# A change to a kernel

A Trainium2 kernel in raw Bass. Each change is traced through the code before it is run; then its result is given, and at the end why.

## The inputs

From the reference program:

~~~python
kernel_name = 'mk_gps_d2_gnn_r8_6b84e8'
~~~

The reference program's inputs, by name, type and shape:

~~~text
x: float32 [1250, 768]
src: int32 [20000]
dst: int32 [20000]
L0_gnn_W: float32 [64, 64]
L0_gnn_attn_l: float32 [1, 12, 64]
L0_gnn_attn_r: float32 [1, 12, 64]
L0_gnn_W_res: float32 [64, 64]
L0_mix_w_qkv: float32 [768, 2304]
L0_mix_w_proj: float32 [768, 768]
L0_mix_b_proj: float32 [768]
L0_ffn_router_w: float32 [8, 768]
L0_ffn_router_b: float32 [8]
L0_ffn_expert_w: float32 [8, 768, 768]
L0_ffn_expert_b: float32 [8, 768]
L1_gnn_W1: float32 [768, 768]
L1_gnn_b1: float32 [768]
L1_gnn_W2: float32 [768, 768]
L1_gnn_b2: float32 [768]
L1_mix_w_qkv: float32 [768, 2304]
L1_mix_w_proj: float32 [768, 768]
L1_mix_b_proj: float32 [768]
L1_ffn_Wg: float32 [8, 768]
L1_ffn_bg: float32 [8]
L1_ffn_W1: float32 [8, 768, 384]
L1_ffn_b1: float32 [8, 384]
L1_ffn_W2: float32 [8, 384, 768]
L1_ffn_b2: float32 [8, 768]
~~~

## The kernel

This version passes the check below. Parts that the changes do not touch are left out, as marked.

~~~python
import concourse.bass as bass
from concourse import mybir
F32 = mybir.dt.float32
FR = mybir.dt.float32r
BF16 = mybir.dt.bfloat16
F16 = mybir.dt.float16
I32 = mybir.dt.int32
U32 = mybir.dt.uint32
ALU = mybir.AluOpType
ACT = mybir.ActivationFunctionType
AX = mybir.AxisListType
P = 128
N = 1250
NT, T = 10, 125
C = 768
KC = C // P
E = 20000
ET = E // T
H, D = 12, 64
NP = H // 2
DW = D + 1
AR = 44
NE = 8
FH = 384
KT = NT * 2
ET_MAX = (2 * N + NE * (P - 1)) // P
ET_MAX += ET_MAX % 2
# ... lines 28 to 34 stand in the diff
LN_EPS = 1e-5
SLOPE = 0.2
TINY = 1e-37
# ... lines 38 to 45 stand in the diff
class Jobs:
    def __init__(self):
        self.owner, self.at = [], {}
    def add(self, name, owners):
        self.at[name] = len(self.owner)
        self.owner += owners
    def filled(self, m):
        return sum(o is not None for o in self.owner[:m + 1])
    def emptied(self, who, m):
        return sum(o == who for o in self.owner[:m + 1])
def plan_jobs():
# ... lines 57 to 81 left out
            j.add(f"proj0_{t - 1}", [v] * 2)
# ... lines 83 to 90 stand in the diff
            for c in range(len(QC)):
                j.add(f"lnt2_{2 * c}", [a] * 2)
                j.add(f"lnt2_{2 * c + 1}", [a] * 2)
# ... lines 94 to 106 stand in the diff
    J = plan_jobs()
    cursor = [(nc.sbuf_base + 63) // 32 * 32]
    def sb(name, shape, dt=F32):
        n = 1
        for s in shape[1:]:
            n *= s
        n *= 2 if dt in (BF16, F16) else 4
        t = nc.alloc_sbuf_tensor_at(name, shape, dt, offset=cursor[0])
        cursor[0] += (n + 31) // 32 * 32
        return t[:]
    PS = nc.alloc_psum_tensor("PS", [P, 8, 512], F32)[:]
    X = sb("X", [T, NT, C])
    xt_base = cursor[0]
    XT = sb("XT", [P, KC, N])
    at_base = cursor[0]
    AT = sb("AT", [T, NT, N], FR)
    ident = sb("ident", [P, P])
    ones = sb("ones", [P, P])
    onesr = sb("onesr", [P, P], FR)
    stats = sb("stats", [T, NT, 12])
    mv = sb("mv", [T, NT, 2])
    std = sb("std", [T, NT])
    rstd = sb("rstd", [T, NT])
# ... lines 130 to 136 left out
    io128 = sb("io128", [T, P], BF16)
# ... lines 138 to 143 stand in the diff
    XN = sb("XN", [T, XNB, C])
    cursor[0] = top - XNB * C * 4
    ARW = sb("ARW", [AR, N])
    cursor[0] = top - XNB * C * 4
# ... lines 148 to 152 left out
    cursor[0] = top - XNB * C * 4 - 8192
# ... lines 154 to 164 left out
    cursor[0] = base
# ... lines 166 to 171 left out
    cursor[0] = small
    QT = sb("QT", [P, KC, N])
    cursor[0] = at_base
    KR = sb("KR", [T, NT, C])
    TQ = sb("TQ", [P, 2, 2, 418])
    BB = sb("BB", [T, C])
# ... lines 178 to 180 left out
    cursor[0] = base
    RBS1 = sb("RB_1", [T, 2, DMAX])
    cursor[0] = base
# ... lines 184 to 194 left out
    cursor[0] = top - XNB * C * 4 - 8192 - 3904
# ... lines 196 to 207 left out
    cursor[0] = base + 5024
    WR = sb("WR", [T, WSLOTS, 2, DMAX])
    RBS += [RBS1, sb("RB_2", [T, 2, DMAX])]
    N1 = sb("N1", [T, 4, P])
# ... lines 212 to 219 stand in the diff
    SELB = sb("SELB", [T, NT + 1, NE])
# ... lines 221 to 238 left out
    cursor[0] = xt_base
# ... lines 240 to 243 left out
    cursor[0] = at_base
# ... lines 245 to 249 left out
    cursor[0] = small
    QK = sb("QK", [P, KC, N])
    K2 = sb("K2", [P, 2, 418])
    JK = sb("JK", [P, 2, 418])
    yg_base = cursor[0]
    YG1 = sb("YG1", [T, YB[1], C])
    assert cursor[0] <= top - XNB * C * 4
    cursor[0] = yg_base
    BB1 = sb("BB1", [T, 2, C])
    assert cursor[0] <= top - XNB * C * 4
    cursor[0] = top - XNB * C * 4 - YB[3] * C * 4
# ... lines 261 to 263 left out
    cursor[0] = gt_base
# ... lines 265 to 268 left out
    assert cursor[0] <= gt_base + NT * 2 * H * 4
# ... lines 270 to 280 stand in the diff
    w_in = [sem("w_in0"), sem("w_in1")]
    consts = sem("consts")
    pe_filled, act_emptied, dve_emptied = sem("pe_filled"), sem("act_emptied"), sem("dve_emptied")
    ln_var, ln_std, xn_ready = sem("ln_var"), sem("ln_std"), sem("xn_ready")
    wide_ready, edge_f, ranged, table_ready = sem("wide_ready"), sem("edge_f"), sem("ranged"), sem("table_ready")
    oh_ready, oh_free, acc_done, arow_ready, tr_filled, tr_emptied = (sem(s) for s in (
        "oh_ready", "oh_free", "acc_done", "arow_ready", "tr_filled", "tr_emptied"))
    vz_ready, gmax_ready, arw_ready, r_exp, r_out, f_ready = (sem(s) for s in (
        "vz_ready", "gmax_ready", "arw_ready", "r_exp", "r_out", "f_ready"))
    wbd_ready, wbd_zero, iota_done = sem("wbd_ready"), sem("wbd_zero"), sem("iota_done")
    w_ready, w_left, acc_full, ut_ready, fin_pe, rdn_ready, n1_ready, fin_dve, pool_step = (sem(s) for s in (
        "w_ready", "w_left", "acc_full", "ut_ready", "fin_pe", "rdn_ready", "n1_ready", "fin_dve", "pool_step"))
    rb_in = [sem(f"rb_in{b}") for b in range(RSLOTS)]
    kexp, qexp, kvb_zero = sem("kexp"), sem("qexp"), sem("kvb_zero")
    gexp_in, gexp_out, gates_ready = sem("gexp_in"), sem("gexp_out"), sem("gates_ready")
    w_used, sum_step = sem("w_used"), sem("sum_step")
# ... lines 297 to 302 stand in the diff
    y_cleared = sem("y_cleared")
    stage_done = sem("stage_done")
    xn_out = [sem(f"xn_out{b}") for b in range(XNB)]
    sel_ready, ranked, tab_ready, y_all = sem("sel_ready"), sem("ranked"), sem("tab_ready"), sem("y_all")
    eb_in, experts_done = sem("eb_in"), sem("experts_done")
    yg_in = {L: [sem(f"yg_in{L}{b}") for b in range(YB[L])] for L in (1, 3)}
    xg_in, turned_n, xgt_ready, y_filled, y_free, ys_out, yg_used, hid_filled, hid_summed, hid_ready, ht_filled, \
        ht_ready = ({L: [sem(f"{n}{L}{b}") for b in range(2)] for L in (1, 3)} for n in (
# ... lines 311 to 318 left out
    def xn_stores(L, b):
        return 32 * (len(range(b, NT, XNB)) * (1 if L == 1 else 2))
# ... lines 321 to 336 left out
    U_EW, U_MIX1, U_GCN, U_FF = 4, 12, 16, 18
# ... lines 338 to 341 left out
    last = lambda name, n: J.at[name] + n - 1
# ... lines 343 to 346 left out
    def _(sp):
        sp.dma_start(EI[:, 0:2, :], src.rearrange("(a p e) -> p a e", a=2, p=80)).then_inc(e_in, 16)
        sp.dma_start(EI[:, 2:4, :], dst.rearrange("(a p e) -> p a e", a=2, p=80)).then_inc(e_in, 16)
        def x_group(g):
            t0, t1 = XGROUPS[g]
            xs = x[t0 * T:t1 * T, :].rearrange("(t p) c -> p t c", p=T)
# ... lines 353 to 369 left out
        def unit_left(u):
            sp.wait_ge(pe_filled, J.filled(used[u]))
# ... lines 372 to 381 left out
        load(1)
# ... lines 383 to 388 stand in the diff
            sp.dma_start(WBD[o:o + D, P + o:P + o + D], gWresT).then_inc(wbd_ready, 16)
# ... lines 390 to 397 left out
        for u, (c, p) in enumerate(UNITS):
# ... lines 399 to 401 left out
            if u >= RSLOTS:
                sp.wait_ge(w_ready, 20 * (u - RSLOTS + 1))
# ... lines 404 to 411 stand in the diff
        expert_loads(1, U_EW, U_MIX1)
        sp.wait_ge(experts_done, 1)
        load(U_MIX1)
        sp.wait_ge(pe_filled, J.filled(J.at["q1_0"]))
        load(U_MIX1 + 1)
        sp.wait_ge(stage_done, 2)
        sp.dma_start(BB1[:, 0, :], b2.partition_broadcast(T)).then_inc(mix_bias, 16)
        sp.dma_start(BB1[:, 1, :], bp1.partition_broadcast(T)).then_inc(mix_bias, 16)
# ... lines 420 to 422 left out
        sp.wait_ge(stage_done, 3)
        sp.dma_start(B1C, b1c).then_inc(misc_in, 16)
        unit_left(U_GCN)
        load(U_GCN + 1)
# ... lines 427 to 434 stand in the diff
        expert_loads(3, U_FF, len(units))
        for t in range(NT):
            sp.wait_ge(yg_used[3], summed(3, 2 * t + 1))
            sp.dma_start(out[t * T:t * T + PA, :], X[0:PA, t, :]).then_inc(stored, 16)
            sp.dma_start(out[t * T + PA:(t + 1) * T, :], X[PA:T, t, :]).then_inc(stored, 16)
        sp.wait_ge(stored, 32 * NT)
    @block.gpsimd
    def _(pool):
        nc.gpsimd.memset(ident, 0.0).then_inc(pool_step, 1)
# ... lines 444 to 451 left out
        nc.gpsimd.iota(gidx_i, pattern=[[T, 2], [T, NT]], base=0, channel_multiplier=0).then_inc(consts, 1)
# ... lines 453 to 458 stand in the diff
            pool.drain()
            nc.gpsimd.tensor_copy(IDX[:, b:b + 1], IDXF[:, b:b + 1])
            pool.drain()
            nc.gpsimd.indirect_dma_start(out=XG[:, b, :], out_offset=None, in_=xn_d,
                                         in_offset=bass.IndirectOffsetOnAxis(ap=IDX[:, b:b + 1], axis=0)
                                         ).then_inc(xg_in[L][b], 16)
        def gathers(L, k):
            ahead = 1 if L == 1 else 2
            pool.wait_ge(tab_ready, k)
            for b in range(XNB):
                pool.wait_ge(xn_out[b], xn_stores(L, b))
# ... lines 470 to 489 left out
    def _(pe):
        def begin(m):
            for k in range(m - 8, -1, -1):
                if k % 8 == m % 8 and J.owner[k]:
                    pe.wait_ge(act_emptied if J.owner[k] == "act" else dve_emptied, J.emptied(J.owner[k], k))
                    break
            return bank(m)
        def transpose_tile(L, t, m):
            pe.wait_ge(xn_ready, L * NT + t + 1)
            for b in range(2):
                ps = begin(m + b)
                for k in range(3):
# ... lines 502 to 513 stand in the diff
        def rows(m0, lhsT, w, t, halves=2, last_inc=None):
            for b in range(halves):
                ps = begin(m0 + b)
                for k in range(KC):
                    last = nc.tensor.matmul(ps[0:T, 0:HC], lhsT[:, k, t * T:(t + 1) * T], w[:, k, b * HC:(b + 1) * HC],
                                            start=(k == 0), stop=(k == KC - 1))
                last.then_inc(pe_filled, 1)
        def columns(m0, w, rhs):
            for q in range(KC):
                for c, (o, n) in enumerate(CH):
# ... lines 524 to 527 left out
                    last.then_inc(pe_filled, 1)
        pe.wait_ge(consts, 1)
        pe.wait_ge(edge_f, 1)
        ps = begin(0)
# ... lines 532 to 535 left out
        ps = begin(J.at["spans"])
# ... lines 537 to 541 left out
        ps = begin(J.at["rng"])
        nc.tensor.transpose(ps[0:1, 0:2 * NT], rng, ident[0:2 * NT, 0:2 * NT]).then_inc(pe_filled, 1)
        pe.wait_ge(gw_in, 48)
        ps = begin(J.at["attn_vec"])
# ... lines 546 to 569 left out
        ps = begin(J.at["att_max"])
# ... lines 571 to 663 left out
        def turned_unit(u):
# ... lines 665 to 667 left out
            if u:
                pe.wait_ge(fin_dve, u)
            for j in range(2):
                for i in range(nt):
                    nc.tensor.transpose(PS[0:T, 4 + j, i * DW:(i + 1) * DW], UT[:, u % 2, j, i * T:(i + 1) * T],
                                        ident[0:DW, 0:DW])
            for i in range(nt):
                t = t0 + i
# ... lines 676 to 681 stand in the diff
                k = u * NT + s
                for j in range(2):
                    if s == 0 and u >= 2:
                        pe.wait_ge(ut_ready, 2 * (u - 2) + j + 1)
                    pe.wait_ge(w_ready, 2 * k + j + 1)
# ... lines 687 to 690 left out
                if s < NT - 1:
# ... lines 692 to 708 stand in the diff
            n = NT * NE
            nc.tensor.matmul(ps[0:T, 0:n], before, SEL.rearrange("p t e -> p (t e)"), start=True, stop=False)
            nc.tensor.matmul(ps[0:T, 0:n], ones[0:T, 0:T], SELB[:, 0:NT, :].rearrange("p t e -> p (t e)"), start=False, stop=True)
            nc.tensor.matmul(ps[0:T, n:n + NE], ones[0:T, 0:T], SELB[:, NT, :], start=True, stop=True).then_inc(pe_filled, 1)
# ... lines 713 to 717 left out
            last.then_inc(pe_filled, 1)
            m = J.at[f"tokens{L}"]
            pe.wait_ge(act_emptied, J.emptied("act", m))
            pe.wait_ge(dve_emptied, J.emptied("dve", m))
# ... lines 722 to 734 left out
        def weights_of(L, n, u0):
            e = nc.tensor.value_load(TAB[0:1, 0, bass.ds(n, 1)], min_val=0, max_val=NE - 1)
            c = copies[u0]
# ... lines 738 to 744 stand in the diff
        def expert0(n, a):
# ... lines 746 to 765 left out
        for c, (o, n) in enumerate(QC):
# ... lines 767 to 769 left out
            pe.wait_ge(act_emptied, J.emptied("act", J.at[f"lnt2_{2 * c + 1}"] + 1))
            for q in range(KC):
                ps = begin(J.at[f"q1_{c}"] + q)
                for k in range(KC):
                    last = nc.tensor.matmul(ps[:, 0:n], w[:, k, q * P:(q + 1) * P], XT[:, k, o:o + n],
                                            start=(k == 0), stop=(k == KC - 1))
# ... lines 776 to 797 stand in the diff
        pe.wait_ge(hf_hi, 20)
        pe.wait_ge(hf_used, 20)
        for q in range(KC):
            for c, (o, n) in enumerate(CH):
# ... lines 802 to 806 left out
                last.then_inc(pe_filled, 1)
        w = weights(U_GCN + 1)
        pe.wait_ge(h1_ready, 18)
# ... lines 810 to 825 stand in the diff
        FC = FH // P
# ... lines 827 to 867 left out
    def _(act):
# ... lines 869 to 886 stand in the diff
        def turned_tile(L, t):
            for b in range(2):
                ps = full(J.at[f"lnt{L}_{t}"] + b)
                nc.scalar.activation(XT[:, 3 * b:3 * b + 3, t * T:(t + 1) * T],
                                     ps[:, 0:3 * T].rearrange("p (k n) -> p k n", k=3), ACT.Copy).then_inc(act_emptied, 1)
# ... lines 892 to 937 left out
        def empty_round(r):
# ... lines 939 to 946 left out
            else:
                w = min(4 * q + 4, NT) - 4 * q
                nc.scalar.activation(AT[:, 4 * q:4 * q + w, g * T:(g + 1) * T],
                                     ps[:, 0:w * T].rearrange("p (s n) -> p s n", s=w), ACT.Copy).then_inc(tr_emptied, 1)
        round_of = {key: r for r, key in enumerate(TRR)}
        act.wait_ge(iota_done, 1)
        nc.scalar.activation(F[:, :, :, D:D + 1], P2.unsqueeze(3), ACT.Copy).then_inc(f_ready, 1)
        for g in range(NT):
# ... lines 955 to 959 left out
            for c, (o, n) in enumerate(CH):
                nc.scalar.activation(AROW[:, g % 2, o:o + n], PS[0:T, 3 * (g % 2) + c, 0:n], ACT.Copy).then_inc(arow_ready, 1)
            if g >= 1:
                for q in range(3):
# ... lines 964 to 977 stand in the diff
            for j in range(2):
                for i in range(nt):
# ... lines 980 to 985 stand in the diff
        def columns_of(L, n, a):
# ... lines 987 to 990 left out
            for b in range(2):
                nc.scalar.activation(XGT[:, a, 3 * b:3 * b + 3, :], PS[:, b0 + b, 0:3 * P].rearrange("p (k n) -> p k n", k=3),
                                     ACT.Copy)
            nc.scalar.drain().then_inc(xgt_ready[L], 1)
# ... lines 995 to 1002 stand in the diff
        nc.scalar.drain().then_inc(y_free[1], 2)
# ... lines 1004 to 1012 left out
        def q1_column(c, q):
# ... lines 1014 to 1017 left out
            nc.scalar.drain().then_inc(act_emptied, 1)
# ... lines 1019 to 1028 left out
        for r in range(18):
# ... lines 1030 to 1035 left out
            nc.scalar.activation(JK[:, r % 2, 0:n], ps[:, 0:n], ACT.Copy, accum_out=SQK[:, 0, q, c:c + 1])
# ... lines 1037 to 1044 stand in the diff
                ps = full(J.at[name] + r)
                if 20 * k + r >= 2:
                    act.wait_ge(hf_used, 20 * k + r - 1)
# ... lines 1048 to 1054 stand in the diff
            q, c = r // 3, r % 3
            o, n = CH[c]
# ... lines 1057 to 1063 stand in the diff
        nc.scalar.drain().then_inc(y_free[3], 1)
# ... lines 1065 to 1071 left out
        def hidden_columns(n):
            act.wait_ge(ht_filled[3], n + 2)
            act.wait_ge(y_filled[3], n + 1)
            nc.scalar.activation(HT, PS[:, 4, 0:FH].rearrange("p (k n) -> p k n", k=FH // P), ACT.Copy).then_inc(ht_ready[3], 1)
# ... lines 1076 to 1086 left out
    def _(dve):
        def full(m):
# ... lines 1089 to 1113 stand in the diff
        V.memset(sel44, 0.0)
# ... lines 1115 to 1129 left out
        ps = full(0)
        V.tensor_copy(ES.rearrange("p a b -> p (a b)"), ps[0:T, 0:320]).then_inc(dve_emptied, 1)
# ... lines 1132 to 1151 left out
        ps = full(J.at["spans"])
# ... lines 1153 to 1155 left out
        ps = full(J.at["rng"])
# ... lines 1157 to 1174 left out
        V.tensor_tensor_scan(out=span[:, 4, :], data0=span[:, 3, :], data1=span[:, 5, :], initial=0.0, op0=ALU.add, op1=ALU.add)
# ... lines 1176 to 1180 left out
        ps = full(J.at["attn_vec"])
# ... lines 1182 to 1184 left out
        step = AR + 2
# ... lines 1186 to 1193 left out
        def spread_of(L, t):
            for b in range(2):
                V.bn_stats(stats[:, t, 6 * b:6 * b + 6], X[:, t, b * HC:(b + 1) * HC])
            V.drain()
            V.bn_aggr(mv[:, t, :], stats[:, t, :])
            V.drain()
            V.tensor_scalar(std[:, t:t + 1], mv[:, t, 1:2], LN_EPS, None, ALU.add).then_inc(ln_var, 1)
        def normal(L, t):
            dve.wait_ge(ln_std, LN_AT[L] + t + 1)
# ... lines 1203 to 1209 stand in the diff
            for g, (t0, t1) in enumerate(XGROUPS):
# ... lines 1211 to 1216 left out
        for t in range(NT):
# ... lines 1218 to 1221 left out
            for b in range(2):
# ... lines 1223 to 1225 left out
                V.scalar_tensor_tensor(out=KR[:, t, b * HC:(b + 1) * HC], in0=ps[0:T, 0:HC], scalar=0.0,
                                       in1=TK[:, n % 2, :], op0=ALU.max, op1=ALU.add).then_inc(dve_emptied, 1)
        for c, (o, n) in enumerate(CH):
            ps = full(J.at["att_rows"] + c)
            V.tensor_reduce(gmax[:, c:c + 1], ps[0:H, 0:n], AX.X, ALU.max)
            V.tensor_copy(ARW[:, o:o + n], ps[0:AR, 0:n]).then_inc(dve_emptied, 1)
# ... lines 1232 to 1234 left out
        for p in range(NP):
# ... lines 1236 to 1240 left out
            V.drain().then_inc(dve_emptied, 1)
        ps = full(J.at["att_max"])
        V.tensor_copy(gcol, ps[0:AR, 0:1]).then_inc(dve_emptied, 1)
        V.drain()
        V.tensor_scalar(ARW[0:H, :], ARW[0:H, :], gcol[0:H, :], None, ALU.subtract)
        V.tensor_scalar(ARW[32:32 + H, :], ARW[32:32 + H, :], gcol[32:32 + H, :], 0.0, ALU.add, ALU.max)
# ... lines 1247 to 1252 stand in the diff
                                   op0=ALU.max, op1=ALU.add).then_inc(dve_emptied, 1)
        V.drain()
        def normal_rows(t):
            for b in range(2):
# ... lines 1257 to 1260 left out
                if b == 0 and t >= 3:
                    dve.wait_ge(pe_filled, J.filled(J.at[f"lint{t - 3}"] + 1))
                V.tensor_tensor(LO[:, t % 3, b * HC:(b + 1) * HC].rearrange("p (k r d) -> p k r d", k=3, r=2),
                                ps[:, :, 0:P].rearrange("p k (r d) -> p k r d", r=2),
                                ld.unsqueeze(3).to_broadcast([T, 3, 2, D]), ALU.mult).then_inc(lo_ready, 1)
                V.drain().then_inc(dve_emptied, 1)
        def add_tile(name, t):
            for b in range(2):
                ps = full(J.at[name] + b)
                xs = X[:, t, b * HC:(b + 1) * HC]
                V.tensor_tensor(xs, ps[0:T, 0:HC], xs, ALU.add).then_inc(dve_emptied, 1)
        def add_rows(name, n=20):
            for r in range(n):
                t, b = r // 2, r % 2
                ps = full(J.at[name] + r)
                xs = X[:, t, b * HC:(b + 1) * HC]
                V.tensor_tensor(xs, ps[0:T, 0:HC], xs, ALU.add).then_inc(dve_emptied, 1)
# ... lines 1278 to 1280 left out
        for t in range(NT):
            if t + 2 < NT:
                normal_rows(t + 2)
# ... lines 1284 to 1292 stand in the diff
        V.tensor_copy(iota, iota_i)
# ... lines 1294 to 1319 left out
        def add_unit(u):
            c, p = UNITS[u]
            t0, nt = DCH[c]
            dve.wait_ge(n1_ready, u + 1)
            z = N1[:, 0:nt, :]
            V.tensor_tensor(z, z, PS[0:T, 6, 0:nt * P].rearrange("p (t c) -> p t c", t=nt), ALU.add)
# ... lines 1326 to 1331 stand in the diff
            for s in range(NT):
# ... lines 1333 to 1339 left out
                for j in range(2):
                    h = 2 * p + j
# ... lines 1342 to 1366 stand in the diff
            step(V.reciprocal(r(2), r(1)))
            step(V.tensor_tensor(g(2), g(1), spread(2), ALU.mult))
# ... lines 1369 to 1440 left out
            V.tensor_tensor(TOK, TOKF, ps[:, ETC:2 * ETC], ALU.add).then_inc(dve_emptied, 1)
            V.drain().then_inc(tab_ready, 1)
        def expert_rows(L, n, a, i):
# ... lines 1444 to 1447 left out
            V.tensor_tensor(YS[:, a, :].rearrange("p (b c) -> p b c", b=2), PS[:, b0:b0 + 2, 0:HC],
                            EBB[L][:, bass.ds(e, 1), :].rearrange("p a (b c) -> p (a b) c", b=2), ALU.add).then_inc(y_free[L], 1)
        def weighted(L, t, n):
            q = 2 * t + n
# ... lines 1452 to 1459 stand in the diff
        with nc.vector.Fori(0, turns1) as i:
            for a in range(2):
                expert_rows(1, i * 2 + a, a, i)
        for t in range(NT):
# ... lines 1464 to 1466 left out
            if t:
                normal(2, t - 1)
            V.drain()
# ... lines 1470 to 1475 stand in the diff
            dve.wait_ge(act_emptied, J.emptied("act", J.at["k1"] + r))
            V.tensor_tensor(QK[:, q, o:o + n], QK[:, q, o:o + n], K2[:, r % 2, 0:n], ALU.mult).then_inc(k2_used, 1)
        V.tensor_reduce(S4[:, 0:3:2, :], SQQ, AX.X, ALU.add)
# ... lines 1479 to 1485 left out
        V.scalar_tensor_tensor(out=SC[:, 4], in0=SC[:, 2], scalar=float(N), in1=SC[:, 3], op0=ALU.mult, op1=ALU.add)
# ... lines 1487 to 1491 left out
        for r in range(18):
            q, c = r // 3, r % 3
            o, n = CH[c]
# ... lines 1495 to 1521 stand in the diff
                dve.wait_ge(hf_hi, 20 * k + r + 1)
                V.tensor_tensor(HH[:, 1, t, b * HC:(b + 1) * HC], HF[:, b, :],
                                HH[:, 0, t, b * HC:(b + 1) * HC].bitcast(F32), ALU.subtract).then_inc(hf_used, 1)
        low_parts(0)
        for r in range(18):
            o, n = CH[r % 3]
            ps = full(J.at["agg1"] + r)
            if r >= 2:
# ... lines 1530 to 1544 stand in the diff
        def hidden_bias(n, a):
# ... lines 1546 to 1565 left out
def kernel(x, src, dst, L0_gnn_W, L0_gnn_attn_l, L0_gnn_attn_r, L0_gnn_W_res, L0_mix_w_qkv, L0_mix_w_proj,
# ... lines 1567 to 1588 left out
    xn_d = nc.dram_tensor("xn_rows", (N, C), F32).ap()
    y_d = nc.dram_tensor("expert_rows", (ET_MAX * P, C), F32).ap()
    graph_transformer(nc, xn_d, y_d, out=out, **args)
    r = _run(nc, [arrays], core_ids=[0])
    return r.results[0]["out_x"]
~~~

## The check

Each version is built for the chip and then run in the instruction-level simulator with its race detector on. The run must end, and the outputs must be finite and agree with the reference within bounds. A version can fail by a data race, a semaphore race, a deadlock, NaN or inf, wrong values, a read of memory that it has not written, or a refusal by the build. The simulator fills memory that was never written with NaN and refuses most reads of bytes that still belong to an earlier tile.

## Change 1, to the kernel above

~~~diff
--- before.py
+++ after.py
@@ -28,7 +28,7 @@
 ETC = ET_MAX + 2
 CH = [(0, 418), (418, 416), (834, 416)]
 XNB = 3
-LN_AT = {0: 0, 1: NT + 1, 2: NT + 1, 3: 2 * NT + 2}
+LN_AT = {L: L * NT for L in range(4)}
 PA = 112
 XGROUPS = [(0, 2), (2, 6), (6, 10)]
 HC = C // 2
@@ -38,8 +38,11 @@
 SLOTS = 4
 WSLOTS = 4
 RSLOTS = 3
-DCH = [(0, 4), (4, 3), (7, 3)]
+DCH = [(0, 4), (4, 4), (8, 2)]
 UNITS = [(c, p) for c in range(len(DCH)) for p in range(NP)]
+LATE = DCH[-1][0]
+LN1_IN = {(c + 1) * NP + 1 + i: DCH[c][0] + i for c in range(len(DCH) - 1) for i in range(DCH[c][1])}
+LG_AT = 384
 DMAX = 4 * T
 QC = [(o, 250) for o in range(0, N, 250)]
 YB = {1: 4, 3: 7}
@@ -83,8 +86,8 @@
     j.add(f"proj0_{NT - 1}", [v] * 2)
     for L in (1, 2, 3):
         if L in (1, 3):
-            j.add(f"lnt{L}", [a] * 20)
-            j.add(f"route{L}", [v])
+            if L == 1:
+                j.add("deg", [a])
             j.add(f"rank{L}", [v])
             j.add(f"tokens{L}", [v])
         else:
@@ -94,13 +97,18 @@
                 j.add(f"q1_{c}", [a] * KC)
             j.add("k1", [a] * 18)
             j.add("v1", [v] * 18)
+            j.add("dinv", [v] * 3)
             j.add("proj1", [v] * 20)
-            j.add("deg", [v] * 3)
-            j.add("dinv", [v] * 3)
             j.add("conv1", [a] * 20)
             j.add("agg1", [v] * 18)
             j.add("conv2", [a] * 20)
-            j.add("agg2", [v] * 20)
+            for t in range(NT + 3):
+                if t < NT:
+                    j.add(f"agg2_{t}", [v] * 2)
+                if 2 <= t < NT + 2:
+                    j.add(f"lnt3_{t - 2}", [a] * 2)
+                if t >= 3:
+                    j.add(f"lg3_{t - 3}", [v])
     return j
 def graph_transformer(nc, xn_d, y_d, x, src, dst, gW, gWT, gWresT, attnT, w0, wp0, bp0, rwT, rb, ewT, eb,
                       W1, b1c, W2, b2, w1, wp1, bp1, fgT, fbg, fW1, fb1, fW2, fb2, out):
@@ -138,6 +146,10 @@
     before = sb("before", [T, T])
     IDXA = sb("IDXA", [T, KT], U32)
     GW = sb("GW", [T, 2, NT])
+    RWS = sb("RWS", [P, 2, KC, NE])
+    RBI = sb("RBI", [T, 2, NE])
+    LG = sb("LG", [T, NT, NE])
+    DT = sb("DT", [T, NT])
     base = cursor[0]
     top = nc.sbuf_usable_end // 32 * 32
     cursor[0] = top - XNB * C * 4
@@ -212,8 +224,6 @@
     RDN = sb("RDN", [T, 2, 4])
     assert cursor[0] <= rb_base, (cursor[0], rb_base)
     cursor[0] = small
-    RW = sb("RW", [P, KC, NE])
-    RB = sb("RB", [T, NE])
     RS = sb("RS", [T, 10, NT, NE])
     R1 = sb("R1", [T, 8, NT])
     SEL = sb("SEL", [T, NT, NE])
@@ -270,11 +280,17 @@
     EBB = {1: EBB1, 3: EBB3}
     cursor[0] = base + KC * C * 4
     HH = sb("HH", [T, 2, NT, C], FR)
+    hf_base = cursor[0]
+    assert hf_base >= yg_base + 2 * C * 4
     HF = sb("HF", [T, 2, HC])
-    DB = sb("DB", [P, N])
-    DT = sb("DT", [T, NT])
     TA = sb("TA", [P, 2, 418])
     B1C = sb("B1C", [P, KC])
+    assert cursor[0] <= top - 5024, cursor[0]
+    cursor[0] = hf_base
+    DG = sb("DG", [T, NT, T])
+    assert cursor[0] <= top - XNB * C * 4
+    cursor[0] = top - 5024
+    DB = sb("DB", [P, N])
     sem = nc.alloc_semaphore
     x_in = [sem(f"x_in{g}") for g in range(len(XGROUPS))]
     e_in, gw_in, c_in = sem("e_in"), sem("gw_in"), sem("c_in")
@@ -297,6 +313,8 @@
     k2_ready, k2_used, deg_sum, deg_root, hf_hi, hf_used, h1_ready, loops = (sem(s) for s in (
         "k2_ready", "k2_used", "deg_sum", "deg_root", "hf_hi", "hf_used", "h1_ready", "loops"))
     lo_ready = sem("lo_ready")
+    tn_filled, tn_emptied, lg_filled, lg_emptied, dg_ready = (sem(s) for s in (
+        "tn_filled", "tn_emptied", "lg_filled", "lg_emptied", "dg_ready"))
     norm_in, norm_out = sem("norm_in"), sem("norm_out")
     mix_bias, small_in, done, stored = sem("mix_bias"), sem("small_in"), sem("done"), sem("stored")
     misc_in = sem("misc_in")
@@ -383,6 +401,9 @@
         x_group(1)
         x_group(2)
         sp.dma_start(BB, bp0.partition_broadcast(T)).then_inc(mix_bias, 16)
+        for n, (w, b) in enumerate(((rwT, rb), (fgT, fbg))):
+            sp.dma_start(RWS[:, n], w.rearrange("(k p) e -> p k e", p=P)).then_inc(small_in, 16)
+            sp.dma_start(RBI[:, n], b.partition_broadcast(T)).then_inc(small_in, 16)
         sp.wait_ge(wbd_zero, 1)
         for o in (0, D):
             sp.dma_start(WBD[o:o + D, o:o + D], gWT).then_inc(wbd_ready, 16)
@@ -404,8 +425,6 @@
             sp.dma_start(RBS[u % RSLOTS][:, :, 0:nt * T],
                          rows_d[2 * p:2 * p + 2, t0 * T:(t0 + nt) * T].partition_broadcast(T)).then_inc(rb_in[u % RSLOTS], 16)
         sp.wait_ge(stage_done, 1)
-        sp.dma_start(RW, rwT.rearrange("(k p) e -> p k e", p=P)).then_inc(small_in, 16)
-        sp.dma_start(RB, rb.partition_broadcast(T)).then_inc(small_in, 16)
         load(U_EW)
         load(U_EW + 1)
         sp.dma_start(EBB1, eb.partition_broadcast(P)).then_inc(eb_in, 16)
@@ -427,8 +446,6 @@
         unit_left(U_GCN + 1)
         load(U_FF)
         sp.wait_ge(stage_done, 4)
-        sp.dma_start(RW, fgT.rearrange("(k p) e -> p k e", p=P)).then_inc(small_in, 16)
-        sp.dma_start(RB, fbg.partition_broadcast(T)).then_inc(small_in, 16)
         load(U_FF + 1)
         sp.dma_start(BH, fb1.partition_broadcast(P)).then_inc(eb_in, 16)
         sp.dma_start(EBB3, fb2.partition_broadcast(P)).then_inc(eb_in, 16)
@@ -453,6 +470,10 @@
         nc.gpsimd.iota(tidx_i, pattern=[[80, 2]], base=0, channel_multiplier=1).then_inc(consts, 1)
         pool.wait_ge(pe_filled, J.filled(J.at[f"proj0_{NT - 1}"] + 1))
         nc.gpsimd.iota(iota_i, pattern=[[1, N]], base=0, channel_multiplier=0).then_inc(consts, 1)
+        pool.wait_ge(w_ready, 2 * NT * len(UNITS))
+        for t in range(NT):
+            d = AT[:, t, t * T:(t + 1) * T]
+            nc.gpsimd.tensor_tensor(d, d.bitcast(F32), ident[0:T, 0:T], ALU.add).then_inc(loops, 1)
         def gather(L, n, b):
             tok = TOK[:, bass.ds(n, 1)]
             nc.gpsimd.tensor_tensor(IDXF[:, b:b + 1], tok, ones[:, 0:1], ALU.mult)
@@ -502,12 +523,6 @@
                     last = nc.tensor.transpose(ps[:, k * T:(k + 1) * T],
                                                XN[:, t % XNB, (3 * b + k) * P:(3 * b + k + 1) * P], ident[0:T, 0:T])
                 last.then_inc(pe_filled, 1)
-        def transposes(L):
-            for t in range(NT):
-                transpose_tile(L, t, J.at[f"lnt{L}"] + 2 * t)
-        def xt_ready(L):
-            m = J.at[f"lnt{L}"] + 19
-            pe.wait_ge(act_emptied, J.emptied("act", m))
         def weights(u):
             pe.wait_ge(w_in[slot_of[u]], arrived(u))
             return W3[slot_of[u]]
@@ -676,6 +691,28 @@
                 last = nc.tensor.matmul(PS[0:T, 6, i * P:(i + 1) * P], XT[:, p, t * T:(t + 1) * T], WBD[:, P:],
                                         start=True, stop=True)
             last.then_inc(fin_pe, 1)
+        pe.wait_ge(small_in, 64)
+        def turned_half(t, b):
+            if b == 0:
+                pe.wait_ge(xn_ready, LN_AT[1] + t + 1)
+                if 0 < t < LATE:
+                    pe.wait_ge(lg_emptied, t)
+            elif t < LATE:
+                pe.wait_ge(tn_emptied, 2 * t + 1)
+            ps = PS[:, 7 if t < LATE else 2 * (t - LATE) + b, :]
+            for k in range(3):
+                last = nc.tensor.transpose(ps[:, k * T:(k + 1) * T],
+                                           XN[:, t % XNB, (3 * b + k) * P:(3 * b + k + 1) * P], ident[0:T, 0:T])
+            last.then_inc(tn_filled, 1)
+        def logits(n, ps, t):
+            for k in range(KC):
+                last = nc.tensor.matmul(ps, XT[:, k, t * T:(t + 1) * T], RWS[:, n, k, :], start=(k == 0), stop=(k == KC - 1))
+            return last
+        def logits1(t):
+            pe.wait_ge(tn_emptied, 2 * t + 2)
+            if t:
+                pe.wait_ge(lg_emptied, t)
+            logits(0, PS[0:T, 7, LG_AT + t * NE:LG_AT + (t + 1) * NE], t).then_inc(lg_filled, 1)
         for u, (c, p) in enumerate(UNITS):
             n = DCH[c][1] * T
             for s in range(NT):
@@ -692,17 +729,27 @@
                     last.then_inc(w_left, 1)
                 if s == 3 and u:
                     turned_unit(u - 1)
+                if u in LN1_IN:
+                    t = LN1_IN[u]
+                    if s in (5, 7):
+                        turned_half(t, (s - 5) // 2)
+                    if s == 9:
+                        logits1(t)
         turned_unit(len(UNITS) - 1)
-        pe.wait_ge(fin_dve, len(UNITS))
+        for t in range(LATE, NT):
+            for b in range(2):
+                turned_half(t, b)
+        for t in range(LATE, NT):
+            logits1(t)
+        pe.wait_ge(lg_emptied, NT)
+        pe.wait_ge(loops, NT)
+        ps = begin(J.at["deg"])
+        for t in range(NT):
+            for s in range(NT):
+                last = nc.tensor.matmul(ps[0:T, 2 * t:2 * t + 2], AT[:, s, t * T:(t + 1) * T], onesr[0:T, 0:2],
+                                        start=(s == 0), stop=(s == NT - 1))
+        last.then_inc(pe_filled, 1)
         def route(L):
-            xt_ready(L)
-            pe.wait_ge(small_in, 32 if L == 1 else 64)
-            ps = begin(J.at[f"route{L}"])
-            for t in range(NT):
-                for k in range(KC):
-                    last = nc.tensor.matmul(ps[0:T, t * NE:(t + 1) * NE], XT[:, k, t * T:(t + 1) * T], RW[:, k, :],
-                                            start=(k == 0), stop=(k == KC - 1))
-            last.then_inc(pe_filled, 1)
             k = 1 if L == 1 else 2
             pe.wait_ge(sel_ready, k)
             ps = begin(J.at[f"rank{L}"])
@@ -738,7 +785,6 @@
             pe.wait_ge(w_in[0], (e // 2) * (16 * c) + arrived(u0))
             pe.wait_ge(w_in[1], ((e + 1) // 2) * (16 * c) + (arrived(u0 + 1) - 16 * c))
             return e % 2
-        transposes(1)
         route(1)
         pe.wait_ge(tab_ready, 1)
         turns1 = nc.tensor.value_load(TAB[0:1, 2, 0:1], min_val=1, max_val=ET_MAX // 2)
@@ -776,22 +822,16 @@
                 last.then_inc(pe_filled, 1)
         for n, name in ((1, "k1"), (2, "v1")):
             columns(J.at[name], weights(U_MIX1 + n), XT)
-        w = weights(U_MIX1 + 3)
-        pe.wait_ge(dve_emptied, J.emptied("dve", J.at["proj1"] - 1))
-        for t in range(NT):
-            rows(J.at["proj1"] + 2 * t, QK, w, t)
-        pe.wait_ge(loops, 1)
-        for c, (o, n) in enumerate(CH):
-            ps = begin(J.at["deg"] + c)
-            for s in range(NT):
-                last = nc.tensor.matmul(ps[:, 0:n], onesr[0:T, :], AT[:, s, o:o + n], start=(s == 0), stop=(s == NT - 1))
-            last.then_inc(pe_filled, 1)
-        pe.wait_ge(deg_root, 2)
+        pe.wait_ge(dg_ready, 1)
         for q in range(3):
             ps = begin(J.at["dinv"] + q)
             for t in range(4 * q, min(4 * q + 4, NT)):
-                last = nc.tensor.transpose(ps[0:T, (t % 4) * P:(t % 4 + 1) * P], DB[:, t * T:(t + 1) * T], ident)
+                last = nc.tensor.matmul(ps[:, (t % 4) * T:(t % 4 + 1) * T], ones[0:T, :], DG[:, t, :], start=True, stop=True)
             last.then_inc(pe_filled, 1)
+        w = weights(U_MIX1 + 3)
+        pe.wait_ge(dve_emptied, J.emptied("dve", J.at["v1"] + 17))
+        for t in range(NT):
+            rows(J.at["proj1"] + 2 * t, QK, w, t)
         w = weights(U_GCN)
         for t in range(NT):
             rows(J.at["conv1"] + 2 * t, XT, w, t)
@@ -810,16 +850,22 @@
         for t in range(NT):
             rows(J.at["conv2"] + 2 * t, XT, w, t)
         pe.wait_ge(hf_used, 40)
-        for t in range(NT):
-            for b in range(2):
-                ps = begin(J.at["agg2"] + 2 * t + b)
-                for s in range(NT):
-                    for v in range(2):
-                        last = nc.tensor.matmul(ps[0:T, 0:HC], AT[:, s, t * T:(t + 1) * T],
-                                                HH[:, v, s, b * HC:(b + 1) * HC],
-                                                start=(s + v == 0), stop=(s == NT - 1 and v == 1))
-                last.then_inc(pe_filled, 1)
-        transposes(3)
+        for t in range(NT + 3):
+            if t < NT:
+                for b in range(2):
+                    ps = begin(J.at[f"agg2_{t}"] + b)
+                    for s in range(NT):
+                        for v in range(2):
+                            last = nc.tensor.matmul(ps[0:T, 0:HC], AT[:, s, t * T:(t + 1) * T],
+                                                    HH[:, v, s, b * HC:(b + 1) * HC],
+                                                    start=(s + v == 0), stop=(s == NT - 1 and v == 1))
+                    last.then_inc(pe_filled, 1)
+            if 2 <= t < NT + 2:
+                transpose_tile(3, t - 2, J.at[f"lnt3_{t - 2}"])
+            if t >= 3:
+                pe.wait_ge(act_emptied, J.emptied("act", J.at[f"lnt3_{t - 3}"] + 1))
+                ps = begin(J.at[f"lg3_{t - 3}"])
+                logits(1, ps[0:T, 0:NE], t - 3).then_inc(pe_filled, 1)
         route(3)
         pe.wait_ge(tab_ready, 2)
         turns3 = nc.tensor.value_load(TAB[0:1, 2, 0:1], min_val=1, max_val=ET_MAX // 2)
@@ -869,18 +915,6 @@
         def full(m):
             act.wait_ge(pe_filled, J.filled(m))
             return bank(m)
-        def transposed(L):
-            act.wait_ge(ln_var, LN_AT[L])
-            nc.scalar.activation(std, std, ACT.Sqrt).then_inc(ln_std, 1)
-            for t in range(NT):
-                if L in (1, 3):
-                    act.wait_ge(xn_ready, L * NT + t + 1)
-                    act.dma_start(xn_d[t * T:t * T + PA, :], XN[0:PA, t % XNB, :]).then_inc(xn_out[t % XNB], 16)
-                    act.dma_start(xn_d[t * T + PA:(t + 1) * T, :], XN[PA:T, t % XNB, :]).then_inc(xn_out[t % XNB], 16)
-                for b in range(2):
-                    ps = full(J.at[f"lnt{L}"] + 2 * t + b)
-                    nc.scalar.activation(XT[:, 3 * b:3 * b + 3, t * T:(t + 1) * T],
-                                         ps[:, 0:3 * T].rearrange("p (k n) -> p k n", k=3), ACT.Copy).then_inc(act_emptied, 1)
         def root(L, t):
             act.wait_ge(ln_var, LN_AT[L] + t + 1)
             nc.scalar.activation(std[:, t:t + 1], std[:, t:t + 1], ACT.Sqrt).then_inc(ln_std, 1)
@@ -964,14 +998,30 @@
                     empty_round(round_of["at", g - 1, q])
         for q in range(3):
             empty_round(round_of["at", NT - 1, q])
+        def keep_rows(L, t):
+            b = t % XNB
+            act.wait_ge(xn_ready, L * NT + t + 1)
+            act.dma_start(xn_d[t * T:t * T + PA, :], XN[0:PA, b, :]).then_inc(xn_out[b], 16)
+            act.dma_start(xn_d[t * T + PA:(t + 1) * T, :], XN[PA:T, b, :]).then_inc(xn_out[b], 16)
+        def empty_half(t, b):
+            act.wait_ge(tn_filled, 2 * t + b + 1)
+            ps = PS[:, 7 if t < LATE else 2 * (t - LATE) + b, :]
+            nc.scalar.activation(XT[:, 3 * b:3 * b + 3, t * T:(t + 1) * T],
+                                 ps[:, 0:3 * T].rearrange("p (k n) -> p k n", k=3), ACT.Copy).then_inc(tn_emptied, 1)
         for u, (c, p) in enumerate(UNITS):
             nt = DCH[c][1]
+            if u - 1 in LN1_IN:
+                keep_rows(1, LN1_IN[u - 1])
+                for b in range(2):
+                    empty_half(LN1_IN[u - 1], b)
             for j in range(2):
                 act.wait_ge(acc_full, 2 * u + j + 1)
                 if u >= 2 and j == 0:
                     act.wait_ge(fin_pe, u - 1)
                 nc.scalar.activation(UT[:, u % 2, j, 0:nt * T], PS[0:DW, 2 * (u % 2) + j, 0:nt * T],
                                      ACT.Copy).then_inc(ut_ready, 1)
+            if u + 1 in LN1_IN:
+                root(1, LN1_IN[u + 1])
             act.wait_ge(rdn_ready, u + 1)
             if u:
                 act.wait_ge(fin_dve, u)
@@ -980,6 +1030,12 @@
                     nc.scalar.activation(N1[:, i, j * D:(j + 1) * D], PS[0:T, 4 + j, i * DW:i * DW + D], ACT.Copy,
                                          scale=RDN[:, j, i:i + 1])
             nc.scalar.drain().then_inc(n1_ready, 1)
+        for t in range(LATE, NT):
+            root(1, t)
+        for t in range(LATE, NT):
+            keep_rows(1, t)
+            for b in range(2):
+                empty_half(t, b)
         def route(k):
             act.wait_ge(gexp_in, k)
             nc.scalar.activation(RS[:, 1], RS[:, 0], ACT.Exp).then_inc(gexp_out, 1)
@@ -995,8 +1051,10 @@
         def store(L, n, a):
             act.wait_ge(y_free[L], n + (3 if L == 1 else 2))
             act.dma_start(y_d[bass.ds(n * P, P), :], YS[:, a, :]).then_inc(ys_out[L][a], 16)
-        transposed(1)
         route(1)
+        ps = full(J.at["deg"])
+        nc.scalar.activation(DT, ps[0:T, 0:2 * NT:2], ACT.Sqrt).then_inc(deg_root, 1)
+        nc.scalar.drain().then_inc(act_emptied, 1)
         act.wait_ge(tab_ready, 1)
         turns1 = nc.scalar.value_load(TAB[0:1, 2, 0:1], min_val=1, max_val=ET_MAX // 2)
         act.wait_ge(y_cleared, 16)
@@ -1037,8 +1095,6 @@
             nc.scalar.drain().then_inc(act_emptied, 1)
         act.wait_ge(norm_in, 1)
         nc.scalar.activation(SC[:, 0:2], S4[:, 2:4], ACT.Sqrt).then_inc(norm_out, 1)
-        act.wait_ge(deg_sum, 1)
-        nc.scalar.activation(DB, DB, ACT.Sqrt).then_inc(deg_root, 1)
         def scaled_rows(name, k):
             for r in range(20):
                 t, b = r // 2, r % 2
@@ -1048,7 +1104,6 @@
                 nc.scalar.activation(HF[:, b, :], ps[0:T, 0:HC], ACT.Copy, scale=DT[:, t:t + 1]).then_inc(act_emptied, 1)
                 nc.scalar.drain()
                 nc.scalar.activation(HH[:, 0, t, b * HC:(b + 1) * HC], HF[:, b, :], ACT.Copy).then_inc(hf_hi, 1)
-        act.wait_ge(dve_emptied, J.emptied("dve", J.at["dinv"] + 2))
         scaled_rows("conv1", 0)
         act.wait_ge(misc_in, 16)
         for r in range(18):
@@ -1057,7 +1112,13 @@
             act.wait_ge(dve_emptied, J.emptied("dve", J.at["agg1"] + r))
             nc.scalar.activation(XT[:, q, o:o + n], TA[:, r % 2, 0:n], ACT.Relu, bias=B1C[:, q:q + 1]).then_inc(h1_ready, 1)
         scaled_rows("conv2", 1)
-        transposed(3)
+        root(3, 0)
+        for t in range(NT + 1):
+            if t + 1 < NT:
+                root(3, t + 1)
+            if t:
+                keep_rows(3, t - 1)
+                turned_tile(3, t - 1)
         route(2)
         act.wait_ge(tab_ready, 2)
         turns3 = nc.scalar.value_load(TAB[0:1, 2, 0:1], min_val=1, max_val=ET_MAX // 2)
@@ -1089,25 +1150,6 @@
             dve.wait_ge(pe_filled, J.filled(m))
             return bank(m)
         V = nc.vector
-        def layer_norm(L):
-            for t in range(NT):
-                for b in range(2):
-                    V.bn_stats(stats[:, t, 6 * b:6 * b + 6], X[:, t, b * HC:(b + 1) * HC])
-            V.drain()
-            for t in range(NT):
-                V.bn_aggr(mv[:, t, :], stats[:, t, :])
-            V.drain()
-            V.tensor_scalar(std, mv[:, :, 1], LN_EPS, None, ALU.add).then_inc(ln_var, 1)
-            dve.wait_ge(ln_std, LN_AT[L])
-            V.reciprocal(rstd, std)
-            V.drain()
-            for t in range(NT):
-                if t >= XNB:
-                    dve.wait_ge(pe_filled, J.filled(J.at[f"lnt{L}"] + 2 * (t - XNB) + 1))
-                    if L in (1, 3):
-                        dve.wait_ge(xn_out[t % XNB], xn_stores(L, t % XNB) - xn_stores(1, t % XNB) + 32 * (t // XNB))
-                V.tensor_scalar(XN[:, t % XNB, :], X[:, t, :], mv[:, t, 0:1], rstd[:, t:t + 1], ALU.subtract,
-                                ALU.mult).then_inc(xn_ready, 1)
         V.memset(ones, 1.0)
         V.memset(WBD, 0.0).then_inc(wbd_zero, 1)
         V.memset(vz, 0.0)
@@ -1203,7 +1245,13 @@
             V.reciprocal(rstd[:, t:t + 1], std[:, t:t + 1])
             V.drain()
             if t >= XNB:
-                dve.wait_ge(pe_filled, J.filled(J.at[f"lnt{L}_{t - XNB}"] + 1))
+                if L == 1:
+                    dve.wait_ge(tn_filled, 2 * (t - XNB) + 2)
+                else:
+                    dve.wait_ge(pe_filled, J.filled(J.at[f"lnt{L}_{t - XNB}"] + 1))
+                if L in (1, 3):
+                    b = t % XNB
+                    dve.wait_ge(xn_out[b], xn_stores(L, b) - xn_stores(1, b) + 32 * (t // XNB))
             V.tensor_scalar(XN[:, t % XNB, :], X[:, t, :], mv[:, t, 0:1], rstd[:, t:t + 1], ALU.subtract,
                             ALU.mult).then_inc(xn_ready, 1)
         def x_arrived(t):
@@ -1247,6 +1295,9 @@
         V.drain().then_inc(arw_ready, 1)
         for r in range(18):
             o, n = CH[r % 3]
+            if r == 9:
+                dve.wait_ge(mix_bias, 16)
+                V.tensor_tensor(X, X, BB.unsqueeze(1).to_broadcast([T, NT, C]), ALU.add)
             ps = full(J.at[f"q0_{r // 3}"] + r % 3)
             dve.wait_ge(qexp, r + 1)
             V.scalar_tensor_tensor(out=QT[:, r // 3, o:o + n], in0=ps[:, 0:n], scalar=0.0, in1=TQ[:, r % 4 // 2, r % 2, 0:n],
@@ -1284,9 +1335,6 @@
             if t:
                 add_tile(f"proj0_{t - 1}", t - 1)
         add_tile(f"proj0_{NT - 1}", NT - 1)
-        dve.wait_ge(mix_bias, 16)
-        V.drain()
-        V.tensor_tensor(X, X, BB.unsqueeze(1).to_broadcast([T, NT, C]), ALU.add)
         V.drain()
         dve.wait_ge(consts, 9)
         V.memset(zeros, 0.0)
@@ -1326,6 +1374,11 @@
             V.drain()
             xs = X[:, t0:t0 + nt, p * P:(p + 1) * P]
             V.scalar_tensor_tensor(out=xs, in0=z, scalar=0.0, in1=xs, op0=ALU.max, op1=ALU.add).then_inc(fin_dve, 1)
+        dve.wait_ge(small_in, 64)
+        def bias_logits(t):
+            dve.wait_ge(lg_filled, t + 1)
+            V.tensor_tensor(LG[:, t, :], PS[0:T, 7, LG_AT + t * NE:LG_AT + (t + 1) * NE], RBI[:, 0, :],
+                            ALU.add).then_inc(lg_emptied, 1)
         for u, (c, p) in enumerate(UNITS):
             t0, nt = DCH[c]
             dve.wait_ge(rb_in[u % RSLOTS], 16 * (u // RSLOTS + 1))
@@ -1342,25 +1395,35 @@
                     V.scalar_tensor_tensor(out=WR[:, k % WSLOTS, j, 0:nt * T], in0=RBS[u % RSLOTS][:, j, 0:nt * T],
                                            scalar=U[:, s, h:h + 1], in1=AT[:, s, t0 * T:(t0 + nt) * T].bitcast(F32),
                                            op0=ALU.max, op1=ALU.mult).then_inc(w_ready, 1)
+                if u in LN1_IN and s == 1:
+                    spread_of(1, LN1_IN[u])
+                if u in LN1_IN and s == 3:
+                    normal(1, LN1_IN[u])
                 if u and s == 6:
                     denominators(u - 1)
+                if u - 1 in LN1_IN and s == 4:
+                    bias_logits(LN1_IN[u - 1])
                 if u and s == 9:
                     add_unit(u - 1)
         denominators(len(UNITS) - 1)
         add_unit(len(UNITS) - 1)
+        V.drain()
+        for t in range(LATE, NT):
+            spread_of(1, t)
+        for t in range(LATE, NT):
+            normal(1, t)
+        for t in range(LATE, NT):
+            bias_logits(t)
         V.drain().then_inc(stage_done, 1)
         def route(L, k, normalised):
-            ps = full(J.at[f"route{L}"])
             g = lambda n: RS[:, n]
             r = lambda n: GW[:, n - 3, :] if n in (3, 4) else R1[:, n, :]
             spread = lambda n: r(n).unsqueeze(2).to_broadcast([T, NT, NE])
             prefb = pref.unsqueeze(1).to_broadcast([T, NT, NE])
             def step(ins):
                 V.drain()
-            step(V.tensor_tensor(g(0), ps[0:T, 0:NT * NE].rearrange("p (t e) -> p t e", e=NE),
-                                 RB.unsqueeze(1).to_broadcast([T, NT, NE]), ALU.add).then_inc(dve_emptied, 1))
-            step(V.tensor_reduce(r(0), g(0), AX.X, ALU.max))
-            step(V.tensor_tensor(g(0), g(0), spread(0), ALU.subtract))
+            step(V.tensor_reduce(r(0), LG, AX.X, ALU.max))
+            step(V.tensor_tensor(g(0), LG, spread(0), ALU.subtract))
             V.drain().then_inc(gexp_in, 1)
             dve.wait_ge(gexp_out, k)
             step(V.tensor_reduce(r(1), g(1), AX.X, ALU.add))
@@ -1452,8 +1515,7 @@
             dve.wait_ge(yg_in[L][q % YB[L]], 16 * (q // YB[L] + 1))
             V.scalar_tensor_tensor(out=X[:, t, :], in0=YG[L][:, q % YB[L], :], scalar=GW[:, n, t:t + 1], in1=X[:, t, :],
                                    op0=ALU.mult, op1=ALU.add).then_inc(yg_used[L], 1)
-        layer_norm(1)
-        dve.wait_ge(small_in, 32)
+        V.drain()
         route(1, 1, True)
         dve.wait_ge(eb_in, 16)
         turns1 = nc.vector.value_load(TAB[0:1, 2, 0:1], min_val=1, max_val=ET_MAX // 2)
@@ -1470,6 +1532,12 @@
             spread_of(2, t)
         V.drain().then_inc(stage_done, 1)
         normal(2, NT - 1)
+        dve.wait_ge(deg_root, 1)
+        V.reciprocal(DT, DT)
+        V.drain()
+        for t in range(NT):
+            V.tensor_scalar(DG[:, t, :], ident[0:T, 0:T], DT[:, t:t + 1], None, ALU.mult)
+        V.drain().then_inc(dg_ready, 1)
         for r in range(18):
             q, c = r // 3, r % 3
             o, n = CH[c]
@@ -1495,27 +1563,17 @@
             ps = full(J.at["v1"] + r)
             V.scalar_tensor_tensor(out=QK[:, q, o:o + n], in0=ps[:, 0:n], scalar=SC[:, 5, q:q + 1], in1=QK[:, q, o:o + n],
                                    op0=ALU.mult, op1=ALU.mult).then_inc(dve_emptied, 1)
+        for q in range(3):
+            ps = full(J.at["dinv"] + q)
+            w = min(4 * q + 4, NT) - 4 * q
+            V.tensor_copy(DB[:, 4 * q * T:(4 * q + w) * T], ps[:, 0:w * T]).then_inc(dve_emptied, 1)
         V.drain()
         dve.wait_ge(mix_bias, 48)
         for b in range(2):
             V.tensor_tensor(X, X, BB1[:, b, :].unsqueeze(1).to_broadcast([T, NT, C]), ALU.add)
             V.drain()
         add_rows("proj1")
-        for t in range(NT):
-            d = AT[:, t, t * T:(t + 1) * T]
-            V.tensor_tensor(d, d.bitcast(F32), ident[0:T, 0:T], ALU.add)
-        V.drain().then_inc(loops, 1)
         V.drain().then_inc(stage_done, 1)
-        for c, (o, n) in enumerate(CH):
-            ps = full(J.at["deg"] + c)
-            V.tensor_copy(DB[:, o:o + n], ps[:, 0:n]).then_inc(dve_emptied, 1)
-        V.drain().then_inc(deg_sum, 1)
-        dve.wait_ge(deg_root, 1)
-        V.reciprocal(DB, DB).then_inc(deg_root, 1)
-        for q in range(3):
-            ps = full(J.at["dinv"] + q)
-            w = min(4 * q + 4, NT) - 4 * q
-            V.tensor_copy(DT[:, 4 * q:4 * q + w].unsqueeze(2), ps[0:T, 0:w * P].rearrange("p (t n) -> p t n", t=w)[:, :, 0:1]).then_inc(dve_emptied, 1)
         def low_parts(k):
             for r in range(20):
                 t, b = r // 2, r % 2
@@ -1530,15 +1588,23 @@
                 dve.wait_ge(h1_ready, r - 1)
             V.tensor_tensor(TA[:, r % 2, 0:n], ps[:, 0:n], DB[:, o:o + n], ALU.mult).then_inc(dve_emptied, 1)
         low_parts(1)
-        for r in range(20):
-            t, b = r // 2, r % 2
-            ps = full(J.at["agg2"] + r)
-            xs = X[:, t, b * HC:(b + 1) * HC]
-            V.scalar_tensor_tensor(out=xs, in0=ps[0:T, 0:HC], scalar=DT[:, t:t + 1], in1=xs, op0=ALU.mult,
-                                   op1=ALU.add).then_inc(dve_emptied, 1)
-        V.drain().then_inc(stage_done, 1)
-        layer_norm(3)
-        dve.wait_ge(small_in, 64)
+        for t in range(NT + 1):
+            if t < NT:
+                for b in range(2):
+                    ps = full(J.at[f"agg2_{t}"] + b)
+                    xs = X[:, t, b * HC:(b + 1) * HC]
+                    V.scalar_tensor_tensor(out=xs, in0=ps[0:T, 0:HC], scalar=DT[:, t:t + 1], in1=xs, op0=ALU.mult,
+                                           op1=ALU.add).then_inc(dve_emptied, 1)
+                V.drain()
+                if t == NT - 1:
+                    V.drain().then_inc(stage_done, 1)
+                spread_of(3, t)
+            if t:
+                normal(3, t - 1)
+            for n in ([t - 3] if 3 <= t < NT else list(range(NT - 3, NT)) if t == NT else []):
+                ps = full(J.at[f"lg3_{n}"])
+                V.tensor_tensor(LG[:, n, :], ps[0:T, 0:NE], RBI[:, 1, :], ALU.add).then_inc(dve_emptied, 1)
+        V.drain()
         route(3, 2, False)
         dve.wait_ge(eb_in, 48)
         turns3 = nc.vector.value_load(TAB[0:1, 2, 0:1], min_val=1, max_val=ET_MAX // 2)
~~~

### Trace

1. Hunks in order.
- `LN_AT = L * NT`: thresholds 0, 10, 20, 30 for `ln_var`/`ln_std`.
- `DCH` = (0,4),(4,4),(8,2); new `LATE`, `LN1_IN`, `LG_AT`.
- `plan_jobs`: drops `lnt1`/`lnt3` blocks and `route{L}`; moves `deg` and `dinv`; splits `agg2`, `lnt3`, `lg3` per tile.
- SBUF: adds `RWS`, `RBI`, `LG`, `DT`; drops `RW`, `RB`; `DG` at `hf_base`; `DB` at `top - 5024`.
- Five new semaphores.
- SP: routing weights loaded early, later loads dropped.
- Pool: adds the diagonal to `AT`, increments `loops`.
- PE: `turned_half`, `logits1` inside the unit loop (bank 7) and, for the late tiles, after it (banks 0 to 3 and 7); `deg`, `dinv`, `agg2` loops rewritten.
- ACT: `keep_rows`, `empty_half`, `root` inside the unit loop; `DT` square root; tile loop for layer 3.
- DVE: `normal` gets L == 1 waits; `BB` added at `r == 9`; `spread_of`, `normal`, `bias_logits` in the unit loop; `DG`, `DB`; merged `agg2` loop.

2. Counters of the layer norms. `root` waits `LN_AT[L] + t + 1`, and `spread_of` and `root` add one each per tile. Layers 0 to 3 add ten each, so layer 1 tile 0 needs 11 and layer 3 tile 9 needs 40. The counts agree. `xn_ready` gets ten per layer, matching `L * NT + t + 1`.

3. `LN1_IN`. For c=0 the keys are 1*6+1+i = 7..10 for tiles 0..3; for c=1 they are 13..16 for tiles 4..7. Tiles 8 and 9 are late. `add_unit(5)`, which finishes tiles 0..3, runs on DVE at u=6, s=9, before `spread_of(1, 0)` at u=7, s=1.

4. Is that read of `X` ordered after the write? No drain is printed between them; several DVE instructions that write `WR` lie between. The Trainium skill says that a same-engine read after write is stale without a wait, and that one intervening DVE op removed it in the measured cases. Lines 1333 to 1339 are left out and may hold a drain. This stays a possible race, not a certain one.

5. Bank 7 sharing. Transposes occupy columns 0:375, logits 384:464, inside 512. `turned_half(t, 0)` waits `lg_emptied >= t`, `turned_half(t, 1)` waits `tn_emptied >= 2t+1`, `logits1(t)` waits `tn_emptied >= 2t+2`. Each PE write to the bank therefore follows the reader's release, and no collision is open. The price is that PE blocks on ACT inside its unit loop, so ACT's order decides whether that release comes.

6. First trip, u=7, t=0, on PE. At s=3 `turned_unit(6)` runs. At s=5, `turned_half(0, 0)` waits `xn_ready >= 11`, transposes, and raises `tn_filled` to 1. At s=7, `turned_half(0, 1)` takes the branch `elif t < LATE: pe.wait_ge(tn_emptied, 2 * t + 1)`, so it needs `tn_emptied >= 1`. The steps s=8 and s=9 of unit 7 lie behind this wait.

7. Who raises `tn_emptied`? Only `empty_half`, through its `.then_inc(tn_emptied, 1)`. ACT calls it in the unit loop under `if u - 1 in LN1_IN:`, with `empty_half(LN1_IN[u - 1], b)`. For tile 0, u - 1 = 7, so the call sits at the start of ACT's iteration 8. In iteration 7, u - 1 = 6 is not a key and nothing is emptied. The second set of calls, for tiles from `LATE`, comes after the whole loop.

8. Can ACT reach iteration 8?
- Iteration 6: it copies `UT`, then `root(1, LN1_IN[7])` waits `ln_var >= 11`, given by DVE at u=7, s=1. Next it waits `rdn_ready >= 7`, which `denominators(6)` should give at DVE u=7, s=6, and the turned output of PE u=7, s=3. All of that is available; `normal(1, 0)` at s=3 has its `ln_std`.
- Iteration 7: it starts with `act.wait_ge(acc_full, 2 * u + j + 1)`, which is `acc_full >= 15`. That is the full count for unit 7, j=0.

9. Does `acc_full` reach 15 before PE passes s=7? The exact incrementing line is left out, but the printed `if s < NT - 1:` branch gives `w_left` for the non-final steps, and ACT copies `PS[0:DW, 2 * (u % 2) + j, ...]` to `UT` as the complete sum over ten source tiles. Step s=9 must be issued first. PE issues in program order and its queue stops at the s=7 wait.

The loop closes: PE at u=7, s=7 waits for `tn_emptied` 1; ACT would give it in iteration 8; ACT is held in iteration 7 by `acc_full` 15; PE gives that only at s=9. No timing opens it, since all waits are fixed program positions. DVE also stalls once its four `WR` slots fill. Pool waits on `w_ready >= 360`, and SP behind `w_ready` and `stage_done`.

10. Could the first half be emptied by another path? `turned_tile` raises `act_emptied`, not `tn_emptied`. `empty_round` raises `tr_emptied`. Nothing else printed names `tn_emptied`.

11. Remaining places.
- `deg`: ten groups of two columns in one bank run one after another; a later start clears bits, not data, so earlier columns survive. The stride `0:2 * NT:2` picks 10 values.
- `dinv`: ones times the diagonal `DG` broadcasts `DT` to 128 partitions, at most 500 columns. It fits a bank.
- Pool's `AT` update is SBUF only, after all 360 `w_ready`, and PE waits `loops >= 10`.
- The removed ACT wait on `dinv`: `conv1` r=0 in `begin` waits for the job eight earlier, `proj1` r=12, emptied by DVE after `BB1` was read and `DT` inverted. Covered.
- `DG` and `HF` share bytes: ACT writes `HF` only after `conv1` is filled, behind PE's reads of `DG`.

12. Layer 3 loop. PE at t transposes tile t-2, whose `normal` ran in DVE trip t-1. ACT in trip t=1 does `root(3, 2)` before `turned_tile(3, 0)`; DVE gives `spread_of(3, 2)` in its trip 2, needing only `agg2_2`, which PE issues before that tile's transposes. DVE empties `lg3_0..6` in trips 3..9 and the last three in trip 10, the job order. No cycle here.

13. Space. `base` grows by 384+64+320+64 = 832 bytes; the hidden allocations prevent a total, so the asserts cannot be settled. Aliases of `XN` at lines 148 to 152 are also left out.

14. Weighing. The wait cycle in unit 7 is certain on every schedule and comes before any output. The missing drain in step 4 is met slightly earlier but is only possible. The forecast is a hang: PE waiting on `tn_emptied`, ACT on `acc_full`.

Verdict before the run: it deadlocks (chance of passing: 4 in 100).

### Result

The version failed with a data race.

~~~text
RaceCondition: Single-core race (core 0)
READ(X_49) without proper synchronization with prior op WRITE(X_49) which is DVE instruction #794, but this READ is only synchronized with DVE instructions through #793.
Prior Instruction I-10100 : DVE TensorScalarPtr out=[dt.float32@X_49_set+640:[[7680, 125], [768, 4], [1, 128]]] in=[dt.float32@N1_123_set:[[512, 125], [1, 512]], 0, dt.float32@X_49_set+640:[[7680, 125], [768, 4], [1, 128]]] op0=AluOpType.max reverse0=False op1=AluOpType.add reverse1=False apply_transpose=False is_tensor_scalar_addr=False is_scalar_tensor_tensor=True is_tensor_tensor_scan=False negate_second_output=False  update:S[fin_dve]++1
Current Instruction I-10109 : DVE BNStats out=[dt.float32@stats_55_set+6:[[120, 125], [1, 6]]] in=[dt.float32@X_49_set+384:[[7680, 125], [1, 384]]] 
~~~

## Trying a fix

Step 4 found it: I-10100 is `add_unit(5)` writing columns 640:768 of tiles 0 to 3; I-10109 is tile 0's second-half `bn_stats` at `s == 1` of unit 7. A drain there serves every key. Steps 6 to 9 hold too, so `empty_half` moves one iteration earlier.

~~~diff
--- before.py
+++ after.py
@@ -1011,8 +1011,8 @@
         for u, (c, p) in enumerate(UNITS):
             nt = DCH[c][1]
-            if u - 1 in LN1_IN:
-                keep_rows(1, LN1_IN[u - 1])
+            if u in LN1_IN:
+                keep_rows(1, LN1_IN[u])
                 for b in range(2):
-                    empty_half(LN1_IN[u - 1], b)
+                    empty_half(LN1_IN[u], b)
             for j in range(2):
                 act.wait_ge(acc_full, 2 * u + j + 1)
@@ -1397,4 +1397,5 @@
                                            op0=ALU.max, op1=ALU.mult).then_inc(w_ready, 1)
                 if u in LN1_IN and s == 1:
+                    V.drain()
                     spread_of(1, LN1_IN[u])
                 if u in LN1_IN and s == 3:
~~~

The drain completes #794 before any tile's statistics are read. ACT now enters iteration 7 after `rdn_ready` 7, which needs PE only through s = 3, and empties both halves before it waits for `acc_full` 15, so PE passes s = 7 and s = 9. Counts and PSUM ownership stay unchanged. The risk left is in hidden lines: memory shared with `XN` during the unit loop, and the tighter `DB` and `HF` space. A pass is somewhat more likely than not. Chance of passing: 66 in 100.

The patched version passed the check.

The run confirms the two hunks together; neither was run alone, and the patched version was not run on a chip. The drain cures the reported race, and the moved `empty_half` keeps the layer norm inside the unit loop. Ending ACT's preceding iteration with the same calls, keyed by `u + 1`, would give the same instruction order, so it is no separate fix.

## Why change 1 failed

The message gives the rule: a DVE read needs synchronization with the earlier DVE write of the same bytes. `.then_inc(fin_dve, 1)` by itself does not order DVE's own later read here, and no printed DVE wait on `fin_dve` stands in between. Before the change, `V.drain().then_inc(stage_done, 1)` separated the last `add_unit` from `layer_norm(1)`.

For the cycle the rule is that a wait must not depend on an increment that comes, in program order, behind that same wait.

On a chip, likely only the checker objects to the missing drain. The vector engine page measured stale reads between consecutive ops and found that one intervening DVE op removed them; four `WR` ops and a `bn_stats` intervene here. This pair is not run on a chip.

The trace in hindsight. Step 4 reached the very pair, then let it go: "This stays a possible race, not a certain one." It weighed the chip's measured behaviour and a drain that the unprinted lines 1333 to 1339 might hold, where the check asks for an explicit order on every schedule. The printed code pointed to the answer: for the late tiles the change puts `V.drain()` between `add_unit(len(UNITS) - 1)` and `spread_of(1, t)`, and in the unit loop it prints none.

Step 14 repeated the error by ranking the race below the hang, though it had noted that the race is met earlier: DVE `u` = 7, `s == 1` precedes PE's `s == 7` wait.

The cycle of steps 6 to 9 is likely a real second fault, but no run showed it: the first run stopped at the race, and the try mended both at once. It assumes that `acc_full` 15 comes after `s` = 7, and that increment is not printed.

To carry over. When a read is moved on the same Vector queue as its producer, into a loop or elsewhere, check that a drain, or a wait on an increment that covers the last write, still separates that write from the first read. The printed DVE wait on `rb_in` at the start of unit 7 lies between the two here, but it counts a DMA and does not cover the write. Under this check, intervening instructions do not stand in for it.
